# A change to a kernel

A Trainium2 kernel in raw Bass. Each change is traced through the code before it is run; then its result is given, and at the end why.

## The inputs

The reference program's inputs, by name, type and shape:

~~~text
L0_attn_hidden_states: float32 [2, 2048, 1024]
L0_attn_w_qkv: float32 [1536, 1024]
L0_attn_b_qkv: float32 [1536]
L0_attn_w_dense: float32 [1024, 1024]
L0_attn_b_dense: float32 [1024]
L0_ffn_W: float32 [1024, 1024]
L0_ffn_b: float32 [1024]
L0_ffn_A: float32 [1024, 32]
L0_ffn_Bmat: float32 [32, 1024]
L0_ffn_LiMEs: float32 [8, 32]
~~~

## The kernel

This version passes the check below. Parts that the changes do not touch are left out, as marked.

~~~python
from contextlib import ExitStack
import concourse.bass as bass
from concourse import mybir
ALU = mybir.AluOpType
ACT = mybir.ActivationFunctionType
F32 = mybir.dt.float32
F16 = mybir.dt.float16
BF16 = mybir.dt.bfloat16
AX = mybir.AxisListType
RMAX = bass.bass_isa.ReduceOp.max
P = 128
B, S, D = 2, 2048, 1024
KC = D // P
N_KV, QH, HD = 8, 4, 32
HALF = HD // 2
GROUPS = B * N_KV
TG = 512
STEPS = B * S // TG
E, RANK = 8, 32
NQK = N_KV * (QH + 1) * HD
NF = NQK // P
NV = N_KV * HD
NAT = E + RANK
W1N = NQK + NV + NAT
BLK, LOCAL, VERT = 64, 16, 8
NT = S // P
NCH = S // TG
SM_SCALE = 1.0 / HD
ALPHA_OVER_RANK = 16.0 / RANK
WS = 256.0
CS = 256.0
SHIFT = 2048.0
NEG = -1.0e30
LOWEST = -3.0e38
LN_EPS = 1e-5
SCALE_EPS = 1e-6
ONES_ROW = 256.0
PSUM_BANK = 512
STACK = 3 * HD
ZROWS = 3 * RANK + 3
VALUES_AT, SUMS_AT, SUMS_LAG = 1, 3, 1
def is_vertical(block):
    return (block + 1) % VERT == 0
def max_banks(t):
    banks = []
    if 2 * t + 1 < LOCAL:
        start, n = 0, P * (t + 1)
    else:
        start, n = BLK * (2 * t - LOCAL + 2), P * (LOCAL // 2)
    full, rest = n // PSUM_BANK, n % PSUM_BANK
    for seg in range(full):
        for h in range(QH):
            banks.append(dict(t=t, heads=[h], pieces=[(start + seg * PSUM_BANK, PSUM_BANK)], seg=seg,
                              mask="diagonal" if rest == 0 and seg == full - 1 else None))
    if rest:
        per = min(QH, PSUM_BANK // rest)
        for h in range(0, QH, per):
            banks.append(dict(t=t, heads=list(range(h, h + per)), pieces=[(start + full * PSUM_BANK, rest)],
                              seg=full, mask="diagonal"))
    if start > 0:
        oldest = 2 * t - LOCAL + 1
        pieces = [(BLK * oldest, BLK)]
        pieces += [(BLK * j, BLK) for j in range(oldest) if is_vertical(j)]
        banks.append(dict(t=t, heads=list(range(QH)), pieces=pieces, seg=full,
                          mask=None if is_vertical(oldest) else "late queries"))
    return banks
def key_units(c):
    per = TG // BLK
    units = []
    for j in range(min(NT, (c + 1) * TG // P)):
        lo, hi = max(per * c, 2 * j), min(per * c + per - 1, 2 * j + LOCAL)
        if is_vertical(2 * j + 1):
            hi = per * c + per - 1
        if lo > hi:
            continue
        far = max(0, hi - max(lo, 2 * j + LOCAL) + 1)
        units.append((j, lo, hi - lo + 1, 2 * j >= per * c, far))
    return sorted(units, key=lambda u: (-(u[2] == per), u[1], u[2] if u[1] == per * c else -u[2]))
def sum_groups(c):
    units = key_units(c)
    spans = [((lo - c * (TG // BLK)) * BLK, n * BLK) for _, lo, n, _, _ in units]
    groups, i = [], 0
    while i < len(units):
        a, wa = spans[i]
        if i + 1 < len(units):
            b, wb = spans[i + 1]
            start, end = max(a, b), min(a + wa, b + wb)
            if end - start >= 2 * BLK:
                direct = []
                for j, (x, w) in ((i, spans[i]), (i + 1, spans[i + 1])):
                    if x < start:
                        direct.append((j, x, start - x))
                    if x + w > end:
                        direct.append((j, end, x + w - end))
                groups.append(((i, i + 1), (start, end - start), direct))
                i += 2
                continue
        groups.append(((i,), None, [(i, a, wa)]))
        i += 1
    return groups
def max_stream():
    out, due = [], []
    for c in range(NCH):
        for t in range(c * NCH, c * NCH + TG // P):
            for bank in max_banks(t):
                out.append(("bank", bank))
                due = [(n - 1, d) for n, d in due]
                while due and due[0][0] == 0:
                    out.append(("row", due.pop(0)[1]))
        out.append(("fold", c))
        due.append((3, c))
    out += [("row", d) for _, d in due]
    return out
def bank_columns(bank):
    return len(bank["heads"]) * sum(w for _, w in bank["pieces"])
def attention_order():
    maxima = max_stream()
    units = [(c, i, u) for c in range(NCH) for i, u in enumerate(key_units(c))]
    total = sum(bank_columns(m[1]) for m in maxima if m[0] == "bank")
    done, row_at = 0, {}
    for kind, m in maxima:
        if kind == "bank":
            done += bank_columns(m)
        elif kind == "row":
            row_at[m] = done
    begin, at = {}, 0
    span = sum(QH * BLK * u[2] for _, _, u in units)
    for c, i, u in units:
        if i == 0:
            begin[c] = at * total / span
        at += QH * BLK * u[2]
    lead = max(row_at[c] - begin[c] for c in range(NCH)) + 10000
    ahead, done = 0, 0
    while done < lead:
        if maxima[ahead][0] == "bank":
            done += bank_columns(maxima[ahead][1])
        ahead += 1
    stream = [(0, m) for m in maxima[ahead:]] + [(1, m) for m in maxima] + [(2, m) for m in maxima[:ahead]]
    order, pos, taken, at = [], 0, 0, 0
    pending, sums_due = [], []
    for s in range(2):
        for c, i, u in units:
            for h in range(QH):
                if h == VALUES_AT and pending:
                    order += values_of(pending[0], sums_due)
                if h == SUMS_AT and pending:
                    pending.pop(0)
                    order += sums_of(sums_due, SUMS_LAG)
                order.append(("scores", s, c, i, u, h))
                at += BLK * u[2]
                while pos < len(stream) and taken < at * total / span:
                    g, (kind, m) = stream[pos]
                    order.append((kind, g, m))
                    if kind == "bank":
                        taken += bank_columns(m)
                    pos += 1
            pending.append((s, c, i, u))
    while pos < len(stream):
        g, (kind, m) = stream[pos]
        order.append((kind, g, m))
        pos += 1
    order += values_of(pending.pop(0), sums_due) + sums_of(sums_due, 0)
    return with_inversions(order), maxima[:ahead]
def with_inversions(order):
    out, due = [], []
    for o in order:
        out.append(o)
        if o[0] == "bank" and due:
            out.append(due.pop(0))
        elif o[0] == "totals":
            due += [("invert", o[1], o[2], piece) for piece in range(TG // P)] + [("split", o[1], o[2])]
    return out + due
def values_of(unit, sums_due):
    s, c, i, u = unit
    last = i == len(key_units(c)) - 1
    groups = sum_groups(c)
    for n, group in enumerate(groups):
        if group[0][-1] == i:
            sums_due.append([s, c, n, group, n == len(groups) - 1, -1])
    return [("values", s, c, i, u, last)] + ([("context", s, c)] if last else [])
def sums_of(sums_due, lag):
    out = []
    for due in sums_due:
        due[-1] += 1
    while sums_due and sums_due[0][-1] >= lag:
        s, c, n, group, last, _ = sums_due.pop(0)
        out.append(("sums", s, c, n, group, last))
        if last:
            out.append(("totals", s, c))
    return out
def mk_recurrent_d1(nc, x, w1, b_qk, b_v, w_out, b_out, b_ffn, adapter_out, limes, limes_t, rope, consts, out):
    q_parts = nc.dram_tensor("q_parts", [2, GROUPS + 1, P, S], F16).ap()
    k_parts = nc.dram_tensor("k_parts", [2, GROUPS + 1, HD, S], F16).ap()
    xt_parts = nc.dram_tensor("xt_parts", [2, STEPS, P, KC * TG], F16).ap()
    ctx_parts = nc.dram_tensor("ctx_parts", [2, GROUPS, NCH, P, TG], F16).ap()
    v_parts = nc.dram_tensor("v_parts", [GROUPS + 1, P, NT * HD], F32).ap()
    with ExitStack() as whole:
        def keep(name, shape, dt):
            return whole.enter_context(nc.sbuf_tensor(name, shape, dt))
        ident32 = keep("ident32", [P, P], F32)
        ident16 = keep("ident16", [P, P], F16)
        ident_bf = keep("ident_bf", [P, P], BF16)
        pair_odd = keep("pair_odd", [P, P], F32)
        mask_q = keep("mask_q", [P, P], BF16)
        mask_k = keep("mask_k", [P, P], BF16)
        mask_early = keep("mask_early", [P, BLK], BF16)
        mask_late = keep("mask_late", [P, BLK], BF16)
        zstack = keep("zstack", [P, B * S], F16)
        bstack = keep("bstack", [P, D], F16)
        banks = [whole.enter_context(nc.psum_tensor(f"bank{i}", [P, PSUM_BANK], F32)) for i in range(8)]
        with ExitStack() as stage:
            natural = stage.enter_context(nc.sbuf_tensor("natural", [P, B * NT, NAT], F32))
            project(nc, x, w1, b_qk, b_v, rope, consts, q_parts, k_parts, xt_parts, ident32, ident16,
                    ident_bf, pair_odd, mask_q, mask_k, mask_early, mask_late, v_parts, natural, banks)
            route(nc, limes, limes_t, adapter_out, b_ffn, natural, ident32, pair_odd, zstack, bstack, banks)
        with ExitStack() as stage:
            w_hi = stage.enter_context(nc.sbuf_tensor("w_hi", [P, 2 * KC, D], F16))
            w_lo = stage.enter_context(nc.sbuf_tensor("w_lo", [P, 2 * KC, D], F16))
            attend(nc, q_parts, k_parts, v_parts, ctx_parts, w_out, w_hi, w_lo, ident16, ident_bf,
                   mask_q, mask_k, mask_early, mask_late, banks)
            finish(nc, x, xt_parts, ctx_parts, w_hi, w_lo, zstack, bstack, b_out, out, banks)
def project(nc, x, w1, b_qk, b_v, rope, consts, q_parts, k_parts, xt_parts, ident32, ident16,
            ident_bf, pair_odd, mask_q, mask_k, mask_early, mask_late, v_parts, natural, banks):
    WP = P
    pieces = [(c, min(WP, W1N - c)) for c in range(0, W1N, WP)]
    TT = TG // P
    STAGES = 3
    with ExitStack() as ctx:
        def sb(name, shape, dt):
            return ctx.enter_context(nc.sbuf_tensor(name, shape, dt))
        def sem(name):
            return ctx.enter_context(nc.semaphore(name))
# ... lines 233 to 255 left out
        TURN, PROJ = banks[0:2], banks[2:6]
# ... lines 257 to 289 left out
        PADS = 5 * 16
        def wait_xt(eng, r, s):
            eng.wait_ge(xt_lo_done, LO0 + r * 2 * KC + (s + 1) * KC)
        TURN_AT = 2
# ... lines 294 to 314 left out
                    def store_xt(s):
                        sp.wait_ge(xt_lo_done, LO0 + r * 2 * KC + (s + 1) * KC)
                        for part, xt in enumerate((xt_hi, xt_lo)):
                            sp.dma_start(xt_parts[part, r * 2 + s],
                                         xt[s][:, :, :].rearrange("p k t -> p (k t)")).then_inc(xt_stored[s], 16)
# ... lines 320 to 343 left out
        @block.gpsimd
        def _(pool):
            nc.gpsimd.memset(zero16[:, :, :], 0.0)
            nc.gpsimd.memset(zero32[:, :, :], 0.0).then_inc(zeroed, 1)
            pool.sem_inc(rotated_done, RING0)
            with pool.Fori(0, B) as b:
                with pool.Fori(0, 2) as rr:
                    r = b * 2 + rr
                    for s in range(2):
                        for f in range(NF):
                            k = r * 2 * NF + s * NF + f
                            pool.wait_ge(parts_done, RING0 + k + 1)
                            pool.wait_ge(r_lo_done, k + 1)
                            nc.gpsimd.tensor_tensor(rotated[f % 2][:, :], by_cos[f % 2][:, :], by_sin[f % 2][:, :],
                                                    ALU.add).then_inc(rotated_done, 1)
# ... lines 359 to 374 left out
                    def deviate(s):
                        act.wait_ge(moments_done, r * 2 * TT + (s + 1) * TT)
                        nc.scalar.activation(deviation[:, :], moments[:, :, 1], ACT.Sqrt,
                                             bias=eps[:, 0:1]).then_inc(deviation_done, 1)
                    def split_xt(s, k):
                        if k == 0:
                            act.wait_ge(projected, r * 2 * (NF + TT) + (s + 1) * (NF + TT))
                            act.wait_ge(xt_stored[s], STORED0 + 32 * r)
                        act.wait_ge(turned, TURNED0 + r * 2 * KC + s * KC + k + 1)
                        nc.scalar.activation(xt_hi[s][:, k, :], TURN[k % 2][:, :], ACT.Copy).then_inc(xt_hi_done, 1)
                    def split_rotated(s, f):
                        act.wait_ge(rotated_done, RING0 + r * 2 * NF + s * NF + f + 1)
                        act.wait_ge(r_stored[f % 2], 64 + r * 64 * NF + s * 64 * (NF // 2) + 64 * (f // 2))
                        nc.scalar.activation(r_hi[f % 2][:, :], rotated[f % 2][:, :], ACT.Copy).then_inc(r_hi_done, 1)
                    def load_x(s):
                        act.wait_ge(turned, r * 2 * KC + (s + 1) * KC)
                        for t in range(TT):
                            act.dma_start(xin[:, t, :], x_v[r * 2 + s, t]).then_inc(x_loaded[t], 16)
# ... lines 393 to 412 left out
        def _(dve):
# ... lines 414 to 419 left out
            for dst, at, w in ((ident32, 0, P), (ident16, 0, P), (ident_bf, 0, P), (pair_odd, P, P),
                               (mask_q, 2 * P, P), (mask_k, 3 * P, P), (mask_early, 4 * P, BLK),
                               (mask_late, 4 * P + BLK, BLK)):
                nc.vector.tensor_copy(dst[:, :], cpack[:, at:at + w]).then_inc(c_ready, 1)
            for n, (c, w) in enumerate(pieces):
                dve.wait_ge(w_hi_done, n + 1)
# ... lines 426 to 450 left out
                    def split_xt(s, k):
                        dve.wait_ge(xt_hi_done, r * 2 * KC + s * KC + k + 1)
                        nc.vector.tensor_tensor(xt_lo[s][:, k, :], TURN[k % 2][:, :], xt_hi[s][:, k, :],
                                                ALU.subtract).then_inc(xt_lo_done, 1)
                    def split_rotated(s, f):
                        dve.wait_ge(r_hi_done, r * 2 * NF + s * NF + f + 1)
                        nc.vector.tensor_tensor(r_lo[f % 2][:, :], rotated[f % 2][:, :], r_hi[f % 2][:, :],
                                                ALU.subtract).then_inc(r_lo_done, 1)
# ... lines 459 to 494 left out
        def _(pe):
            pe.sem_inc(turned, TURNED0)
            pe.sem_inc(projected, PROJ0)
            pe.wait_ge(c_ready, 8)
            pe.wait_ge(w_lo_done, len(pieces))
            with pe.Fori(0, B) as b:
                with pe.Fori(0, 2) as rr:
                    r = b * 2 + rr
                    def turn(s, k):
                        if k == 0:
                            pe.wait_ge(xn_done, r * 2 * TT + (s + 1) * TT)
                        pe.wait_ge(xt_lo_done, r * 2 * KC + s * KC + k + 1)
                        for t in range(TT):
                            last = nc.tensor.transpose(TURN[k % 2][:, t * P:(t + 1) * P],
                                                       xin[:, t, k * P:(k + 1) * P], ident32[:, :])
                        last.then_inc(turned, 1)
                    for k in range(KC):
                        turn(0, k)
                    for s in range(2):
                        wait_xt(pe, r, s)
                        for i in range(NF + TT):
# ... lines 516 to 522 left out
                            for k in range(KC):
# ... lines 524 to 533 left out
                                for m, (stay, move) in enumerate(pairs):
                                    last = nc.tensor.matmul(dst, stay, move, start=(k == 0 and m == 0),
                                                            stop=(k == KC - 1 and m == 2))
                            last.then_inc(projected, 1)
def route(nc, limes, limes_t, adapter_out, b_ffn, natural, ident32, pair_odd, zstack, bstack, banks):
    NTOK = B * NT
    with ExitStack() as ctx:
        def sb(name, shape, dt):
            return ctx.enter_context(nc.sbuf_tensor(name, shape, dt))
        def sem(name):
            return ctx.enter_context(nc.semaphore(name))
# ... lines 545 to 577 left out
        def _(sp):
            sp.dma_start(lim[:, :], limes).then_inc(loaded, 16)
            sp.dma_start(lim_t[:, :], limes_t).then_inc(loaded, 16)
            sp.dma_start(amat[:, :], adapter_out).then_inc(loaded, 16)
            sp.dma_start(brow[:, :], b_ffn).then_inc(loaded, 16)
            sp.wait_ge(b_steps, 5)
            for i in range(3):
                sp.dma_start(bstack[3 * RANK + i:3 * RANK + i + 1, :], bparts[0:1, i, :]).then_inc(b_placed, 16)
            sp.wait_ge(b_placed, 48)
        @block.tensor
        def _(pe):
            pe.wait_ge(loaded, 64)
            for i in range(STEPS):
                for t in range(TG // P):
                    last = nc.tensor.matmul(banks[i][0:RANK, t * P:(t + 1) * P], natural[:, i * 4 + t, E:NAT],
                                            ident32[:, :], start=(t == 0), stop=(t == 3))
                last.then_inc(pe_step, 1)
            pe.wait_ge(act_step, STEPS)
            for t in range(NTOK):
                last = nc.tensor.matmul(banks[0][:, t * E:(t + 1) * E], z_t[:, t // 4, (t % 4) * P:(t % 4 + 1) * P],
                                        lim_t[:, :], start=(t == 0), stop=(t == NTOK - 1))
            last.then_inc(pe_step, 1)
            pe.wait_ge(dve_step, 2)
            nc.tensor.matmul(banks[1][:, :], pair_odd[:, :], both[:, :, :].rearrange("p a n -> p (a n)"),
                             start=True, stop=True).then_inc(pe_step, 1)
            pe.wait_ge(mixed, 1)
            for i in range(STEPS):
                for t in range(TG // P):
                    last = nc.tensor.matmul(banks[i][0:E, t * P:(t + 1) * P], weights[:, i * 4 + t, :],
                                            ident32[:, :], start=(t == 0), stop=(t == 3))
                last.then_inc(pe_step, 1)
            for i in range(STEPS):
                pe.wait_ge(act_step, STEPS + 3 + i)
# ... lines 611 to 613 left out
        def _(act):
            for i in range(STEPS):
                act.wait_ge(pe_step, i + 1)
                nc.scalar.activation(z_t[:, i, :], banks[i][0:RANK, :], ACT.Copy).then_inc(act_step, 1)
            act.wait_ge(reduced, 1)
            nc.scalar.activation(work[:, :, :], work[:, :, :], ACT.Exp).then_inc(act_step, 1)
            act.wait_ge(reduced, 2)
            nc.scalar.activation(logits[:, :, :], equal[:, :, :], ACT.Exp, scale=-2.0).then_inc(act_step, 1)
            for i in range(STEPS):
                act.wait_ge(pe_step, STEPS + 2 + i + 1)
                nc.scalar.activation(w_t[:, i, :], banks[i][0:E, :], ACT.Copy).then_inc(act_step, 1)
        @block.gpsimd
        def _(pool):
            pool.wait_ge(dve_step, 3)
            nc.gpsimd.partition_all_reduce(top_all[:, :], tops[:, :], P, RMAX).then_inc(zstacked, 1)
        @block.vector
        def _(dve):
            count = [0]
            def step(ins):
                count[0] += 1
                ins.then_inc(b_steps, 1)
                dve.wait_ge(b_steps, count[0])
            def wide(t):
                return t[:, :].unsqueeze(2).to_broadcast([P, NTOK, E])
# ... lines 638 to 671 left out
            step(nc.vector.scalar_tensor_tensor(work[:, :, :].rearrange("p t e -> p (t e)"),
                                                equal[:, :, :].rearrange("p t e -> p (t e)"), -2.0,
                                                probs[:, :, :].rearrange("p t e -> p (t e)"), ALU.mult, ALU.add))
            step(nc.vector.tensor_reduce(m2[:, :], work[:, :, :], AX.X, ALU.max))
            step(nc.vector.tensor_scalar(ties[:, :], ties[:, :], 2.0, None, ALU.is_ge))
            step(nc.vector.tensor_tensor(ties[:, :], ties[:, :], m1[:, :], ALU.mult))
            step(nc.vector.tensor_tensor(m2[:, :], m2[:, :], ties[:, :], ALU.max))
            nc.vector.tensor_tensor(equal[:, :, :], probs[:, :, :], wide(m2), ALU.subtract).then_inc(reduced, 1)
            dve.wait_ge(act_step, STEPS + 2)
            step(nc.vector.tensor_scalar(logits[:, :, :], logits[:, :, :], 1.0, None, ALU.add))
            step(nc.vector.reciprocal(logits[:, :, :], logits[:, :, :]))
            step(nc.vector.tensor_tensor(work[:, :, :], probs[:, :, :], logits[:, :, :], ALU.mult))
            step(nc.vector.tensor_reduce(m1[:, :], work[:, :, :], AX.X, ALU.add))
            step(nc.vector.tensor_scalar(m1[:, :], m1[:, :], 1e-9, None, ALU.add))
            step(nc.vector.reciprocal(m1[:, :], m1[:, :]))
            nc.vector.tensor_tensor(weights[:, :, :], work[:, :, :], wide(m1), ALU.mult).then_inc(mixed, 1)
            for i in range(STEPS):
                dve.wait_ge(pe_step, 2 * STEPS + 2 + i + 1)
                toks = slice(i * TG, (i + 1) * TG)
                step(nc.vector.scalar_tensor_tensor(zp[:, i % 2, :], banks[i][0:RANK, :], ALPHA_OVER_RANK,
                                                    z_t[:, i, :], ALU.mult, ALU.mult))
                step(nc.vector.tensor_copy(zstack[0:RANK, toks], zp[:, i % 2, :]))
                nc.vector.tensor_copy(zstack[2 * RANK:3 * RANK, toks], zp[:, i % 2, :])
                nc.vector.tensor_tensor(zstack[RANK:2 * RANK, toks], zp[:, i % 2, :], zstack[0:RANK, toks], ALU.subtract)
            nc.vector.tensor_copy(m1[:, :], m2[:, :]).then_inc(mixed, 1)
            dve.wait_ge(mixed, 2)
def attend(nc, q_parts, k_parts, v_parts, ctx_parts, w_out, w_hi, w_lo, ident16, ident_bf,
           mask_q, mask_k, mask_early, mask_late, banks):
    order, lead = attention_order()
    UNITS = len([1 for o in order if o[0] == "values"])
    BANKS = len([1 for o in order if o[0] in ("bank", "row")])
    LEAD_BANKS = len([1 for k, _ in lead if k in ("bank", "row")])
    LEAD_ROWS = len([1 for k, _ in lead if k == "row"])
    LEAD_FOLDS = len([1 for k, _ in lead if k == "fold"])
    MAXRING, SCORERING, PROBRING, ADDRING = 3, 3, 5, 2
    SUMS = [o for o in order if o[0] == "sums"]
    ADDS = [o for o in SUMS if o[4][1] is not None]
    STEPS2 = GROUPS // 2
    with ExitStack() as ctx:
        def sb(name, shape, dt):
            return ctx.enter_context(nc.sbuf_tensor(name, shape, dt))
        def sem(name):
            return ctx.enter_context(nc.semaphore(name))
        q_stack = [sb(f"q_stack{i}", [STACK + 1, QH, S], F16) for i in range(2)]
        k_stack = [sb(f"k_stack{i}", [STACK + 1, S], F16) for i in range(2)]
        v_slot = [sb(f"v_slot{i}", [P, NT, HD], F32) for i in range(2)]
        ones = sb("ones", [P, HD], F32)
        partial = [sb(f"partial{i}", [P, NCH, 3, QH * (TG // P)], F32) for i in range(2)]
        top = [sb(f"top{i}", [P, NCH, QH * (TG // P)], F32) for i in range(2)]
        shift = [sb(f"shift{i}", [P, NCH, QH * (TG // P)], F16) for i in range(2)]
        shift_row = [sb(f"shift_row{i}", [QH * (TG // P), P], F16) for i in range(2)]
        probs = [sb(f"probs{i}", [P, QH, TG], F32) for i in range(PROBRING)]
        pair = [sb(f"pair{i}", [P, QH, TG], F32) for i in range(ADDRING)]
        total = [sb(f"total{i}", [P, TG], F32) for i in range(2)]
        context = [sb(f"context{i}", [P, TG], F32) for i in range(2)]
        scaled = sb("scaled", [P, TG], F32)
        c_hi = [sb(f"c_hi{i}", [P, TG], F16) for i in range(2)]
        c_lo = [sb(f"c_lo{i}", [P, TG], F16) for i in range(2)]
        wst = sb("wst", [P, D], F32)
        MAXB, SCOREB, CTXB, SUMB = banks[0:3], banks[3:6], banks[6], banks[7]
        qk_loaded = [sem(f"qk_loaded{i}") for i in range(2)]
        set_up = sem("set_up")
# ... lines 734 to 738 left out
        score_full = sem("score_full")
        prob_done = sem("prob_done")
# ... lines 741 to 752 left out
        TILES = TG // P
        MAX0 = MAXRING
        PROB0 = SCORERING
        VAL0 = PROBRING
        CTX0 = 2
        PLACED = 16 * QH
        ROW0 = PLACED
        ONE0 = 1
        def group_of(r, g):
            return r * 2 + g
        def load_group(eng, slot, n):
            q = q_stack[slot]
            k = k_stack[slot]
            for row, part in enumerate((0, 1, 0)):
                for a in range(2):
                    at = row * HD + a * HALF
                    eng.dma_start(q[at:at + HALF, :, :],
                                  q_parts[part, n, a * QH * HALF:(a + 1) * QH * HALF, :].rearrange("(h r) t -> r h t", r=HALF)
                                  ).then_inc(qk_loaded[slot], 16)
            for row, part in enumerate((0, 0, 1)):
                eng.dma_start(k[row * HD:(row + 1) * HD, :], k_parts[part, n]).then_inc(qk_loaded[slot], 16)
            eng.dma_start(v_slot[slot][:, :, :].rearrange("p t d -> p (t d)"), v_parts[n]).then_inc(qk_loaded[slot], 16)
        LOADS = 10 * 16
        def unit_end(s, c):
            return sum(len(key_units(i)) for i in range(NCH)) * s + sum(len(key_units(i)) for i in range(c + 1))
        def prob_slot(unit):
            return unit % PROBRING
        def first_unit(s, c):
            return unit_end(s, c) - len(key_units(c))
        def sums_before(s, c):
            return len([1 for o in SUMS if (o[1], o[2]) < (s, c)])
        def freed_by(unit):
            adds = sums = 0
            before = unit - PROBRING
            a = 0
            for n, (_, s, c, _, (members, added, direct), _) in enumerate(SUMS):
                a += added is not None
                if before >= 0 and before in [first_unit(s, c) + m for m in members]:
                    if added is not None:
                        adds = a
                    if before in [first_unit(s, c) + m for m, _, _ in direct]:
                        sums = n + 1
            return adds, sums
        block = ctx.enter_context(nc.Block())
        @block.sync
        def _(sp):
            w_v = w_out.rearrange("(m p) d -> m p d", p=P)
            def load_weights(r, i):
                sp.wait_ge(wst_lo, ONE0 + 2 * r + i)
                sp.dma_start(wst[:, :], w_v[r * 2 + i]).then_inc(wst_loaded, 16)
            def store(r, s, c):
                k = (s * NCH + c) % 2
                sp.wait_ge(c_lo_done, CTX0 + r * 2 * NCH + s * NCH + c + 1)
                for part, half in enumerate((c_hi, c_lo)):
                    sp.dma_start(ctx_parts[part, group_of(r, s), c], half[k][:, :]).then_inc(c_stored[k], 16)
            def place_row(r, k, n, c, slot):
                sp.wait_ge(max_read, MAX0 + r * BANKS + k + 1)
                for h in range(QH):
                    sp.dma_start(q_stack[slot][STACK:STACK + 1, h, c * TG:(c + 1) * TG],
                                 shift_row[n % 2][h * TILES:(h + 1) * TILES, :]).then_inc(row_placed[n % 2], 16)
# ... lines 813 to 819 left out
            with sp.Fori(0, STEPS2) as r:
                sp.wait_ge(values_done, VAL0 + r * UNITS)
                load_group(sp, 1, r * 2 + 1)
                load_weights(r, 0)
                k, n = LEAD_BANKS, LEAD_ROWS
                for o in order:
# ... lines 826 to 834 left out
                    if o[0] == "context":
# ... lines 836 to 838 left out
                        if (s, c) == (0, NCH - 1):
                            sp.wait_ge(values_done, VAL0 + r * UNITS + UNITS // 2)
                            load_group(sp, 0, r * 2 + 2)
                store(r, 1, NCH - 1)
# ... lines 843 to 847 left out
        @block.gpsimd
        def _(pool):
            for i in range(2):
                nc.gpsimd.memset(k_stack[i][STACK:STACK + 1, :], SHIFT).then_inc(set_up, 1)
# ... lines 852 to 854 left out
            pool.sem_inc(c_stored[1], 32)
            def split(r, s, c):
                k = (s * NCH + c) % 2
                n = r * 2 * NCH + s * NCH + c + 1
                pool.wait_ge(context_out, CTX0 + n)
                pool.wait_ge(c_stored[k], 32 + r * 32 * NCH + 32 * ((s * NCH + c) // 2))
                pool.wait_ge(c_lo_done, CTX0 + n - 1)
                pool.wait_ge(inverted, r * 2 * NCH * TILES + (s * NCH + c + 1) * TILES)
                nc.gpsimd.tensor_tensor(c_hi[k][:, :], context[k][:, :], total[k][:, :], ALU.mult)
                nc.gpsimd.tensor_tensor(scaled[:, :], context[k][:, :], total[k][:, :], ALU.mult).then_inc(scaled_done, 1)
                pool.wait_ge(scaled_done, n)
                nc.gpsimd.tensor_tensor(c_lo[k][:, :], scaled[:, :], c_hi[k][:, :],
                                        ALU.subtract).then_inc(c_lo_done, 1)
            def add(r, a):
                _, s, c, n, (members, (start, width), _), _ = ADDS[a]
                at = [(key_units(c)[m][1] - c * (TG // BLK)) * BLK for m in members]
                units = [first_unit(s, c) + m for m in members]
                pool.wait_ge(prob_done, PROB0 + r * QH * UNITS + (units[1] + 1) * QH)
                pool.wait_ge(summed, ONE0 + r * len(SUMS) + (SUMS.index(ADDS[a - ADDRING]) + 1 if a >= ADDRING else 0))
                first, second = (probs[prob_slot(u)][:, :, start - x:start - x + width] for u, x in zip(units, at))
                nc.gpsimd.tensor_tensor(pair[a % ADDRING][:, :, 0:width], first, second, ALU.add).then_inc(pair_added, 1)
            with pool.Fori(0, STEPS2) as r:
                a = unit = 0
# ... lines 878 to 888 left out
        def _(act):
# ... lines 890 to 892 left out
            with act.Fori(0, STEPS2) as r:
                k = 0
                unit = -1
                for o in order:
                    if o[0] == "scores":
                        _, s, c, i, (j, lo, n, diagonal, far), h = o
                        if h == 0:
                            unit += 1
                            act.wait_ge(values_done, r * UNITS + max(unit + 1, VAL0))
                            adds, sums = freed_by(unit)
                            if adds or unit < PROBRING:
                                act.wait_ge(pair_added, ONE0 + r * len(ADDS) + adds)
                            if sums or unit < PROBRING:
                                act.wait_ge(summed, ONE0 + r * len(SUMS) + sums)
                        act.wait_ge(score_full, r * QH * UNITS + k + 1)
                        nc.scalar.activation(probs[prob_slot(unit)][:, h, 0:BLK * n], SCOREB[k % SCORERING][:, 0:BLK * n],
                                             ACT.Exp, scale=SM_SCALE).then_inc(prob_done, 1)
                        k += 1
                    elif o[0] == "context":
                        _, s, c = o
                        q = s * NCH + c
                        act.wait_ge(values_done, VAL0 + r * UNITS + unit_end(s, c))
                        act.wait_ge(c_lo_done, r * 2 * NCH + q + 1)
                        nc.scalar.activation(context[q % 2][:, :], CTXB[:, :], ACT.Copy).then_inc(context_out, 1)
                        if q in (1, 5):
                            i = q // 4
# ... lines 919 to 921 left out
                    elif o[0] == "totals":
                        _, s, c = o
                        q = s * NCH + c
                        act.wait_ge(summed, ONE0 + r * len(SUMS) + sums_before(s, c) + len(sum_groups(c)))
                        act.wait_ge(c_lo_done, r * 2 * NCH + q + 1)
                        nc.scalar.activation(total[q % 2][:, :], SUMB[:, :], ACT.Copy,
                                             scale=1.0 / CS).then_inc(total_out, 1)
        @block.vector
        def _(dve):
# ... lines 931 to 936 left out
            def take(r, k, bank, slot):
                t, c = bank["t"], bank["t"] // TILES
                heads = bank["heads"]
                w = sum(x for _, x in bank["pieces"])
                dve.wait_ge(max_full, r * BANKS + k + 1)
                dst = partial[slot][:, c, bank["seg"], heads[0] * TILES + t % TILES:heads[-1] * TILES + t % TILES + 1:TILES]
                src = MAXB[k % MAXRING][:, 0:len(heads) * w].rearrange("p (h w) -> p h w", w=w)
                nc.vector.tensor_reduce(dst, src, AX.X, ALU.max).then_inc(max_read, 1)
            def fold(r, k, c, slot, n):
                dve.wait_ge(max_read, MAX0 + r * BANKS + k)
                nc.vector.tensor_reduce(top[slot][:, c, :], partial[slot][:, c, :, :].rearrange("p s n -> p n s"),
                                        AX.X, ALU.max).then_inc(folded, 1)
                dve.wait_ge(folded, r * 2 * NCH + n + 1)
                nc.vector.tensor_scalar(shift[slot][:, c, :], top[slot][:, c, :], -1.0 / SHIFT, None,
                                        ALU.mult).then_inc(shift_done, 1)
            def row(r, k, n):
                dve.wait_ge(max_full, r * BANKS + k + 1)
                dve.wait_ge(row_placed[n % 2], PLACED * (NCH * r + n // 2) + ROW0)
                nc.vector.tensor_copy(shift_row[n % 2][:, :], MAXB[k % MAXRING][0:QH * TILES, 0:P]).then_inc(max_read, 1)
            dve.sem_inc(row_placed[0], ROW0)
            dve.sem_inc(row_placed[1], ROW0)
# ... lines 958 to 969 left out
            with dve.Fori(0, STEPS2) as r:
                k, n, f = LEAD_BANKS, LEAD_ROWS, LEAD_FOLDS
                for o in order:
# ... lines 973 to 982 left out
                    elif o[0] == "invert":
# ... lines 984 to 986 left out
                        if piece == 0:
                            dve.wait_ge(total_out, ONE0 + r * 2 * NCH + q + 1)
                        nc.vector.reciprocal(total[q % 2][:, now], total[q % 2][:, now]).then_inc(inverted, 1)
                        if piece == 0 and q in (1, 5):
                            i = q // 4
# ... lines 992 to 995 left out
        def _(pe):
# ... lines 997 to 999 left out
            def wait_max_bank(r, k):
                if isinstance(r, int):
                    if k >= MAXRING:
                        pe.wait_ge(max_read, k + 1)
                else:
                    pe.wait_ge(max_read, r * BANKS + max(k + 1, LEAD_BANKS + MAX0))
            def max_bank(r, k, bank, slot):
                dst = MAXB[k % MAXRING]
# ... lines 1008 to 1025 left out
                for m, (o, a, b) in enumerate(mms):
                    last = nc.tensor.matmul(o, a, b, start=(m == 0), stop=(m == len(mms) - 1), skip_group_check=True)
                last.then_inc(max_full, 1)
            def max_row(r, k, n, c, slot):
                wait_max_bank(r, k)
                pe.wait_ge(shift_done, r * 2 * NCH + n + 1)
                nc.tensor.matmul(MAXB[k % MAXRING][0:QH * TILES, 0:P], shift[slot][:, c, :], ident16[:, :], start=True,
                                 stop=True).then_inc(max_full, 1)
            def scores(r, k, s, u, h):
                j, lo, n, diagonal, far = u
                dst = SCOREB[k % SCORERING]
                pe.wait_ge(prob_done, r * QH * UNITS + max(k + 1, PROB0))
                mms = [(dst[:, 0:BLK * n], k_stack[s][:, j * P:(j + 1) * P], q_stack[s][:, h, lo * BLK:(lo + n) * BLK])]
                if diagonal:
                    mms.append((dst[:, 0:P], ident_bf[:, :], mask_k[:, :]))
                if far:
                    mms.append((dst[:, BLK * (n - far):BLK * n].rearrange("p (a w) -> p a w", w=BLK), ident_bf[:, :],
                                mask_early[:, :].unsqueeze(1).to_broadcast([P, far, BLK])))
                for m, (o, a, b) in enumerate(mms):
                    last = nc.tensor.matmul(o, a, b, start=(m == 0), stop=(m == len(mms) - 1), skip_group_check=True)
                last.then_inc(score_full, 1)
            def products(r, unit, s, c, i, u, last_of_chunk):
                j, lo, n, diagonal, far = u
                at = (lo - c * (TG // BLK)) * BLK
                pe.wait_ge(prob_done, PROB0 + r * QH * UNITS + (unit + 1) * QH)
                if i == 0:
                    pe.wait_ge(context_out, CTX0 + r * 2 * NCH + s * NCH + c)
                for h in range(QH):
                    last = nc.tensor.matmul(CTXB[h * HD:(h + 1) * HD, at:at + BLK * n], v_slot[s][:, j, :],
                                            probs[prob_slot(unit)][:, h, 0:BLK * n], start=(i == 0),
                                            stop=last_of_chunk, skip_group_check=True, tile_position=(0, h * HD))
                last.then_inc(values_done, 1)
            def sums(r, a, s, c, n, group, last_of_chunk):
                members, added, direct = group
                if n == 0:
                    pe.wait_ge(total_out, ONE0 + r * 2 * NCH + s * NCH + c)
                if added is not None:
                    pe.wait_ge(pair_added, ONE0 + r * len(ADDS) + a + 1)
                pieces = [] if added is None else [(pair[a % ADDRING], 0, *added)]
                for m, start, width in direct:
                    at = (key_units(c)[m][1] - c * (TG // BLK)) * BLK
                    pieces.append((probs[prob_slot(first_unit(s, c) + m)], start - at, start, width))
                for x, (src, at, start, width) in enumerate(pieces):
                    for h in range(QH):
                        last = nc.tensor.matmul(SUMB[h * HD:(h + 1) * HD, start:start + width], ones[:, :],
                                                src[:, h, at:at + width], start=(n == 0 and x == 0),
                                                stop=last_of_chunk and x == len(pieces) - 1,
                                                skip_group_check=True, tile_position=(0, h * HD))
                last.then_inc(summed, 1)
            pe.wait_ge(qk_loaded[0], LOADS)
            k = n = 0
            for kind, m in lead:
                if kind == "bank":
                    max_bank(0, k, m, 0)
                    k += 1
                elif kind == "row":
                    max_row(0, k, n, m, 0)
                    k += 1
                    n += 1
            with pe.Fori(0, STEPS2) as r:
                k, n = LEAD_BANKS, LEAD_ROWS
                kk = 0
                unit = a = 0
                seen = set()
                for o in order:
                    if o[0] == "bank":
                        if o[1] > 0 and o[1] not in seen:
                            seen.add(o[1])
                            pe.wait_ge(qk_loaded[o[1] % 2], LOADS * r + (LOADS if o[1] == 1 else 2 * LOADS))
                        max_bank(r, k, o[2], o[1] % 2)
                        k += 1
# ... lines 1097 to 1115 left out
def finish(nc, x, xt_parts, ctx_parts, w_hi, w_lo, zstack, bstack, b_out, out, banks):
    TT, NH = TG // P, D // PSUM_BANK
    PAIRS = TT * NH
    with ExitStack() as ctx:
        def sb(name, shape, dt):
            return ctx.enter_context(nc.sbuf_tensor(name, shape, dt))
        def sem(name):
            return ctx.enter_context(nc.semaphore(name))
# ... lines 1124 to 1131 left out
        GATEB, DENSEB = banks[0:4], banks[4:8]
# ... lines 1133 to 1144 left out
        LOADS = 16 * (2 + 2 * N_KV)
# ... lines 1146 to 1163 left out
        @block.gpsimd
        def _(pool):
            pool.sem_inc(result_done, RESULTS0)
            with pool.Fori(0, STEPS // 2) as r:
                for n in range(2 * PAIRS):
                    s, t, half = n // PAIRS, n % PAIRS // NH, n % NH
                    if n % PAIRS == 0:
                        pool.wait_ge(xres_loaded[s], 16 * r + 16)
                    pool.wait_ge(stored[n % 2], 16 + r * 16 * PAIRS + 16 * (n // 2))
                    pool.wait_ge(gated_done, RING2 + r * 2 * PAIRS + n + 1)
                    nc.gpsimd.tensor_tensor(result[n % 2][:, :], gated[n % 2][:, :],
                                            xres[s][:, t, half * PSUM_BANK:(half + 1) * PSUM_BANK],
                                            ALU.add).then_inc(result_done, 1)
# ... lines 1177 to 1183 left out
                def store(n):
                    act.wait_ge(result_done, RESULTS0 + r * 2 * PAIRS + n + 1)
                    s, t, half = n // PAIRS, n % PAIRS // NH, n % NH
                    act.dma_start(o_v[r * 2 + s, t][:, half * PSUM_BANK:(half + 1) * PSUM_BANK],
                                  result[n % 2][:, :]).then_inc(stored[n % 2], 16)
# ... lines 1189 to 1216 left out
        def _(pe):
            pe.sem_inc(dense_full, FULL0)
            with pe.Fori(0, STEPS // 2) as r:
                for n in range(2 * PAIRS):
# ... lines 1221 to 1233 left out
                    for k in range(KC):
                        for m, (part, w) in enumerate(((0, w_hi), (0, w_lo), (1, w_hi))):
                            last = nc.tensor.matmul(DENSEB[n % 4][:, :], ct[s][part][:, k, toks], w[:, k, cols],
                                                    start=(k == 0 and m == 0), stop=(k == KC - 1 and m == 2))
                    last.then_inc(dense_full, 1)
def kernel(L0_attn_hidden_states, L0_attn_w_qkv, L0_attn_b_qkv, L0_attn_w_dense, L0_attn_b_dense,
           L0_ffn_W, L0_ffn_b, L0_ffn_A, L0_ffn_Bmat, L0_ffn_LiMEs):
# ... lines 1241 to 1258 left out
    rope = np.stack([np.tile(cos, (2 * QH, 1)), np.concatenate([np.tile(sin, (QH, 1)), np.tile(-sin, (QH, 1))])], axis=1)
# ... lines 1260 to 1280 left out
    args = [nc.dram_tensor(name, a.shape, F32, kind="ExternalInput").ap() for name, a in arrays.items()]
    out = nc.dram_tensor("out", (B * S, D), F32, kind="ExternalOutput").ap()
# ... lines 1283 to 1286 left out
~~~

## The check

Each version is built for the chip and then run in the instruction-level simulator with its race detector on. The run must end, and the outputs must be finite and agree with the reference within bounds. A version can fail by a data race, a semaphore race, a deadlock, NaN or inf, wrong values, a read of memory that it has not written, or a refusal by the build. The simulator fills memory that was never written with NaN and refuses most reads of bytes that still belong to an earlier tile.

## Change 1, to the kernel above

~~~diff
--- before.py
+++ after.py
@@ -38,7 +38,8 @@
 PSUM_BANK = 512
 STACK = 3 * HD
 ZROWS = 3 * RANK + 3
-VALUES_AT, SUMS_AT, SUMS_LAG = 1, 3, 1
+MAXRING, SCORERING, PROBRING, ADDRING = 3, 3, 5, 2
+HOP, PLACING, LEAD, PACE_SLACK = 180.0, 4000.0, 10000, 0
 def is_vertical(block):
     return (block + 1) % VERT == 0
 def max_banks(t):
@@ -113,6 +114,24 @@
     return out
 def bank_columns(bank):
     return len(bank["heads"]) * sum(w for _, w in bank["pieces"])
+def work_of(kind, item):
+    if kind == "bank":
+        columns = bank_columns(item)
+        return 0.42 * columns + (56 if item["mask"] else 0) + 20, 1.04 * columns + 70
+    if kind == "row":
+        return 60, 150
+    if kind == "fold":
+        return 0, 250
+    if kind == "scores":
+        _, _, n, diagonal, far = item
+        return 27 * n + 27 * far + (56 if diagonal else 0), 54 * n + 60
+    if kind == "values":
+        return 117 * item[2], 0
+    if kind == "sums":
+        _, added, direct = item
+        added = added[1] if added else 0
+        return 1.83 * (added + sum(w for _, _, w in direct)), 9.0 * added + 80
+    raise ValueError(kind)
 def attention_order():
     maxima = max_stream()
     units = [(c, i, u) for c in range(NCH) for i, u in enumerate(key_units(c))]
@@ -129,65 +148,119 @@
         if i == 0:
             begin[c] = at * total / span
         at += QH * BLK * u[2]
-    lead = max(row_at[c] - begin[c] for c in range(NCH)) + 10000
+    lead = max(row_at[c] - begin[c] for c in range(NCH)) + LEAD
     ahead, done = 0, 0
     while done < lead:
         if maxima[ahead][0] == "bank":
             done += bank_columns(maxima[ahead][1])
         ahead += 1
     stream = [(0, m) for m in maxima[ahead:]] + [(1, m) for m in maxima] + [(2, m) for m in maxima[:ahead]]
-    order, pos, taken, at = [], 0, 0, 0
-    pending, sums_due = [], []
-    for s in range(2):
-        for c, i, u in units:
-            for h in range(QH):
-                if h == VALUES_AT and pending:
-                    order += values_of(pending[0], sums_due)
-                if h == SUMS_AT and pending:
-                    pending.pop(0)
-                    order += sums_of(sums_due, SUMS_LAG)
-                order.append(("scores", s, c, i, u, h))
-                at += BLK * u[2]
-                while pos < len(stream) and taken < at * total / span:
-                    g, (kind, m) = stream[pos]
-                    order.append((kind, g, m))
-                    if kind == "bank":
-                        taken += bank_columns(m)
-                    pos += 1
-            pending.append((s, c, i, u))
-    while pos < len(stream):
-        g, (kind, m) = stream[pos]
-        order.append((kind, g, m))
-        pos += 1
-    order += values_of(pending.pop(0), sums_due) + sums_of(sums_due, 0)
-    return with_inversions(order), maxima[:ahead]
-def with_inversions(order):
-    out, due = [], []
-    for o in order:
-        out.append(o)
-        if o[0] == "bank" and due:
-            out.append(due.pop(0))
-        elif o[0] == "totals":
-            due += [("invert", o[1], o[2], piece) for piece in range(TG // P)] + [("split", o[1], o[2])]
-    return out + due
-def values_of(unit, sums_due):
-    s, c, i, u = unit
-    last = i == len(key_units(c)) - 1
-    groups = sum_groups(c)
-    for n, group in enumerate(groups):
-        if group[0][-1] == i:
-            sums_due.append([s, c, n, group, n == len(groups) - 1, -1])
-    return [("values", s, c, i, u, last)] + ([("context", s, c)] if last else [])
-def sums_of(sums_due, lag):
-    out = []
-    for due in sums_due:
-        due[-1] += 1
-    while sums_due and sums_due[0][-1] >= lag:
-        s, c, n, group, last, _ = sums_due.pop(0)
-        out.append(("sums", s, c, n, group, last))
-        if last:
-            out.append(("totals", s, c))
-    return out
+    scores = [(s, c, i, u, h) for s in range(2) for c, i, u in units for h in range(QH)]
+    order, inversions = [], []
+    pe = act = dve = pool = 0.0
+    read, exps, unit_exps = [0.0] * MAXRING, [0.0] * SCORERING, {}
+    values, sums, free = [], [], {}
+    placed, shifted = {}, {}
+    pos = at = taken = 0
+    n_scores = n_values = n_adds = 0
+    unit_at = {(s, c, i): n for n, (s, c, i) in
+               enumerate((s, c, i) for s in range(2) for c, i, _ in units)}
+    add_free, out_at = [0.0] * ADDRING, [0.0, 0.0]
+    while at < len(scores) or pos < len(stream) or values or sums:
+        options = []
+        if at < len(scores):
+            s, c, i, u, h = scores[at]
+            ready = max(exps[-SCORERING], free.get(unit_at[s, c, i] - PROBRING, 0.0) - 700)
+            blocked = any(m == ("row", c) and g == s for g, m in stream[pos:])
+            ready = max(ready, placed.get((s, c), 0.0))
+            pace = n_scores * total / span + PACE_SLACK
+            before = unit_at[s, c, i] - PROBRING
+            blocked = blocked or before >= n_values or any(
+                before == unit_at[x[1], x[2], m] for x in sums for m in x[4][0])
+            if not blocked:
+                options.append((ready, 2 if taken >= pace - PACE_SLACK else 3, "scores"))
+        if pos < len(stream):
+            g, (kind, m) = stream[pos]
+            ready = read[-MAXRING] if kind != "fold" else 0.0
+            if kind == "row":
+                ready = max(ready, shifted[g, m])
+            options.append((ready, 3 if n_scores * total / span <= taken else 2, "max"))
+        if values:
+            options.append((values[0][0], 1, "values"))
+        if sums:
+            options.append((sums[0][0], 0, "sums"))
+        now = [o for o in options if o[0] <= pe]
+        ready, _, kind = min(now, key=lambda o: (o[1], o[0])) if now else min(options, key=lambda o: (o[0], o[1]))
+        pe = max(pe, ready)
+        if kind == "scores":
+            mine, next_one = work_of("scores", u)
+            pe += mine
+            act = max(act, pe + HOP) + next_one
+            exps.append(act + HOP)
+            order.append(("scores", s, c, i, u, h))
+            at += 1
+            n_scores += BLK * u[2]
+            if h == QH - 1:
+                unit_exps[s, c, i] = act + HOP
+                values.append((act + HOP, s, c, i, u))
+                for n, group in enumerate(sum_groups(c)):
+                    if group[0][-1] == i:
+                        wait = max(unit_exps[s, c, i], pool, add_free[-ADDRING])
+                        if group[1] is not None:
+                            pool = wait + work_of("sums", group)[1]
+                            for m in group[0]:
+                                free[unit_at[s, c, m]] = pool + HOP
+                        sums.append((pool + HOP if group[1] is not None else act + HOP, s, c, n, group))
+                        if group[1] is not None:
+                            add_free.append(pool + 3000)
+        elif kind == "max":
+            g, (kind, m) = stream[pos]
+            pos += 1
+            mine, next_one = work_of(kind, m)
+            pe += mine
+            order.append((kind, g, m))
+            dve = max(dve, pe + HOP) + next_one
+            if kind == "fold":
+                shifted[g, m] = dve + HOP
+                continue
+            read.append(dve + HOP)
+            if kind == "bank":
+                taken += bank_columns(m)
+            else:
+                placed[g, m] = dve + PLACING
+            if inversions:
+                o = inversions.pop(0)
+                order.append(o)
+                if o[0] == "invert":
+                    dve += 870
+                else:
+                    pool = max(pool, dve) + 3500
+        elif kind == "values":
+            _, s, c, i, u = values.pop(0)
+            pe = max(pe, out_at[0] if i == 0 else 0.0) + work_of("values", u)[0]
+            n_values += 1
+            k = unit_at[s, c, i]
+            free[k] = max(free.get(k, 0.0), pe + HOP)
+            last = i == len(key_units(c)) - 1
+            order.append(("values", s, c, i, u, last))
+            if last:
+                order.append(("context", s, c))
+                act = max(act, pe + HOP) + 480
+                out_at[0] = act + HOP
+        else:
+            _, s, c, n, group = sums.pop(0)
+            pe = max(pe, out_at[1] if n == 0 else 0.0) + work_of("sums", group)[0]
+            for m, _, _ in group[2]:
+                k = unit_at[s, c, m]
+                free[k] = max(free.get(k, 0.0), pe + HOP)
+            last = n == len(sum_groups(c)) - 1
+            order.append(("sums", s, c, n, group, last))
+            if last:
+                order.append(("totals", s, c))
+                act = max(act, pe + HOP) + 480
+                out_at[1] = act + HOP
+                inversions += [("invert", s, c, piece) for piece in range(TG // P)] + [("split", s, c)]
+    return order + inversions, maxima[:ahead]
 def mk_recurrent_d1(nc, x, w1, b_qk, b_v, w_out, b_out, b_ffn, adapter_out, limes, limes_t, rope, consts, out):
     q_parts = nc.dram_tensor("q_parts", [2, GROUPS + 1, P, S], F16).ap()
     k_parts = nc.dram_tensor("k_parts", [2, GROUPS + 1, HD, S], F16).ap()
@@ -703,7 +776,6 @@
     LEAD_BANKS = len([1 for k, _ in lead if k in ("bank", "row")])
     LEAD_ROWS = len([1 for k, _ in lead if k == "row"])
     LEAD_FOLDS = len([1 for k, _ in lead if k == "fold"])
-    MAXRING, SCORERING, PROBRING, ADDRING = 3, 3, 5, 2
     SUMS = [o for o in order if o[0] == "sums"]
     ADDS = [o for o in SUMS if o[4][1] is not None]
     STEPS2 = GROUPS // 2
@@ -1059,6 +1131,8 @@
                 members, added, direct = group
                 if n == 0:
                     pe.wait_ge(total_out, ONE0 + r * 2 * NCH + s * NCH + c)
+                if direct:
+                    pe.wait_ge(prob_done, PROB0 + r * QH * UNITS + (first_unit(s, c) + members[-1] + 1) * QH)
                 if added is not None:
                     pe.wait_ge(pair_added, ONE0 + r * len(ADDS) + a + 1)
                 pieces = [] if added is None else [(pair[a % ADDRING], 0, *added)]
~~~

### Trace

1. The hunks, in diff order.
   - Constants: `VALUES_AT, SUMS_AT, SUMS_LAG` go. `MAXRING, SCORERING, PROBRING, ADDRING = 3, 3, 5, 2` becomes global, and `HOP, PLACING, LEAD, PACE_SLACK` arrive.
   - `work_of` is new and returns cost estimates.
   - `attention_order` becomes a simulated list scheduler. `with_inversions`, `values_of` and `sums_of` go.
   - `attend` loses its local ring constants, whose values are the same.
   - `sums` on the Tensor engine gains a `prob_done` wait when `direct` is non-empty.
   - No buffer, bank or shape changes. Only the order of the instructions and that one wait do.

2. Does the Python run? `work_of("scores", u)` unpacks five fields, and `u` has five. `work_of("sums", group)` unpacks three, and a group has three. `"values"` reads `item[2]`, the block count. `exps`, `read` and `add_free` start with enough zeros for their negative indices. The generator's own `g, m` do not leak. The left-out lines might name a removed constant; no printed line does.

3. `ready = max(ready, shifted[g, m])` has no default. Could a fold fall in the lead while its row does not?
   - Columns per chunk are 5120, 13312, 17408 and 18432, total 54272.
   - A row follows its fold by three 512-column banks, the last row directly, so rows stand at 6656, 19968, 37376 and 54272.
   - The units' blocks per chunk are 20, 52, 69 and 77, total 218, so `begin` is 0, 4979, 17925 and 35102.
   - The largest difference is 19451, and with `LEAD` it is 29451.
   - After t = 9 the sum is 27136. Five more banks of t = 10 reach 29696.
   - The lead therefore holds folds 0 and 1 and rows 0 and 1, while fold 2 and row 2 are both in the stream. For g = 1 and g = 2 the stream starts at the first bank. No key is missing.

4. Ring counts. Banks are 11 + 27 + 36 + 36 = 110 plus 4 rows, so `BANKS` = 228, a multiple of 3, and `MAXB[k % MAXRING]` stays continuous over the trips. Units are 4 + 8 + 12 + 13 = 37, so `UNITS` = 74. 74 % 5 = 4, so the probs slots restart at 0 each trip. For unit < 5, `max(unit + 1, VAL0)` and the zero-extra waits on `pair_added` and `summed` demand the whole earlier trip. Scores have 296 % 3 = 2, and `max(k + 1, PROB0)` does the same there.

5. Is probs overwritten too early? Unit 5 writes slot 0, and Scalar waits for `values_done` of 6 = VAL0 + 1, so unit 0 is consumed. Unit 40 waits for 41, so unit 35 is consumed; unit 73 needs unit 68. `freed_by` is recomputed from the new `SUMS`. `sums` is popped from the front and filled in group order, so the counts are monotone. Closed by `act.wait_ge(summed, ...)` and `act.wait_ge(pair_added, ...)`.

6. Can such a wait point forward in the order and hang? Scores of unit u are withheld while `before >= n_values`, and while any pending sums entry has `before` as a member. If `before` is the first of a pair, its partner is `before + 1`, whose four scores are already emitted, so the group is in the list or done. Every such wait points to an earlier item. When scores are blocked, `values`, `sums` or a maximum still offers an option, so the Python loop ends too.

7. Sums may now precede the values of the same unit. A direct-only group becomes ready at the same `act + HOP` as the values and has priority 0. The old order had the `prob_done` wait in `products` ahead of it; here that cover is lost. The new line `PROB0 + r * QH * UNITS + (first_unit(s, c) + members[-1] + 1) * QH` covers it. For unit 0 in trip 0 it asks 3 + 4 = 7, exactly four activations beyond the initial 3. For a pair, `members[-1]` is the later unit, and Scalar increments in unit order. A group with no direct piece reads only `pair`, after `pair_added`. Closed.

8. CTXB and SUMB. Values stay first-in first-out, and the next chunk's `i == 0` waits for `context_out`. Sums stay first-in first-out, and `n == 0` waits for `total_out`. The start flags sit on the same first matmuls as before, since the group order within a chunk is unchanged. Interleaving the two streams touches different banks, whose written bits the Trainium skill (PSUM) describes as cleared per bank and quadrant.

9. Inversions. `totals` queues four inverts and a split, and each later bank or row emits one; what remains comes at the end. Scalar's `totals` q waits for `c_lo_done` of q + 1, that is split q − 2. Could split q − 2 come after it? That needs fewer than five maxima over a whole intervening chunk.
   - Tightest case: totals 3 to context 5, with 4 + 8 units between. Those carry 72 of 218 blocks, about 17900 columns of maxima by pace, or some 35 banks.
   - At the tail the queue may hold q = 6 and 7, and totals 7 needs only split 5. That would break only if the stream ended before or soon after totals 5.
   - The modelled vector work per half is about 80 µs against about 90 µs for Tensor, so maxima cannot run that far ahead.

10. Group loads. Bank g = 2 waits for `qk_loaded[0]`, which the sync queue starts after the 37th values. A g = 2 bank ordered before that context would hang. Reaching g = 2 takes the rest of g = 0 (24576 columns) and all 54272 of g = 1, against 54272 of pace at the halfway point. The surplus needed is about 24600 columns, roughly 25 µs of modelled vector work ahead of pace. Maxima get priority 3 once they are ahead, and the `read[-MAXRING]` limit holds them. Not expected.

11. Overwriting q_stack[0]: the last s = 0 scores are withheld until row 3 of g = 0 is emitted, and that row follows all g = 0 banks. `values_done` of `UNITS // 2` therefore implies that those reads are over. Slot 1 is guarded by `VAL0 + r * UNITS` at the trip's start.

12. Rows. `scores` is withheld until `("row", c)` for its s has left the stream. Vector's row n waits for row n − 2 to be placed, so the two-deep `shift_row` and its counter cannot be met by a later row's DMAs. The Tensor wait for the row is in left-out lines.

13. Pool's placement of `add` and `split` is left out. If adds follow `sums` entries, every wait points backward. If they follow the second member's values, an added group's sums are modelled ready at least 80 + 9·128 ns after the scores, so those values normally come first. The weight staging at q = 1 and 5 is partly unseen too; invert (0, 1) has 12 units of slack before context (0, 2).

14. Weighing. No ring, count or guard was found broken. The riskiest new access is the direct read of `probs` in `sums` ahead of `products`, and the added `pe.wait_ge(prob_done, ...)` closes it. The residual risk is a hang through a badly paced order or the unseen Pool lines. The forecast is a pass.

Verdict before the run: it passes the check (chance of passing: 82 in 100).

### Result

The version passed the check.

## Why change 1 passed

A near version failed with a data race:

~~~text
RaceCondition: Single-core race (core 0)
WRITE(probs1) without proper synchronization with prior op READ(probs1) which is PE instruction #3801, but this WRITE is only synchronized with PE instructions through #3790.
Prior Instruction I-8251 :  PE Matmult out=[dt.float32@bank7_set+32768:[[512, 32], [1, 64]]] in=[dt.float32@probs1_set+1024:[[2048, 128], [1, 64]], dt.float32@ones_set:[[32, 128], [1, 32]]] start_tensor_calc=False stop_tensor_calc=False tile_size=(128, 32) tile_position=(0, 64) 
[cut]
~~~

From that version to this one:

~~~diff
--- before.py
+++ after.py
@@ -1132,4 +1132,6 @@
                 if n == 0:
                     pe.wait_ge(total_out, ONE0 + r * 2 * NCH + s * NCH + c)
+                if direct:
+                    pe.wait_ge(prob_done, PROB0 + r * QH * UNITS + (first_unit(s, c) + members[-1] + 1) * QH)
                 if added is not None:
                     pe.wait_ge(pair_added, ONE0 + r * len(ADDS) + a + 1)
~~~

The riskiest place is a `sums` group with only direct pieces. The new scheduler makes it ready at `act + HOP`, like the unit's values, but at priority 0 against 1. Tensor can therefore meet the sums before `products`, whose `prob_done` wait used to come first, and no `pair_added` wait applies.

The near version differs only by lacking `if direct:` and its `pe.wait_ge(prob_done, ...)`. Its message names a Tensor read of `probs1` into bank7 (`SUMB`), 64 columns wide, at `tile_position=(0, 64)`, so head 2. Among direct-only groups, a 64-column piece at column 0 belongs to units 18, 31, 55 and 68. Only 31 % 5 = 1, so this is s = 0, c = 3.

The racing write is likely that unit's own exponential, since the write for unit 36, the next in the slot, is held by `freed_by`. The read could thus run before its data exists. The added wait asks for all four activations of the group's last member. Scalar issues them in unit order, so earlier members are covered too.

The deciding rule, from the message and the code, is that, with no barrier between the two, a read on one engine needs a wait that covers the other engine's write. The remaining ring waits follow the regenerated order through `freed_by` and `SUMS`, and the scheduler withholds scores until their slot's consumers have been emitted.

On a chip. No chip run of this version is shown, and a pass in the simulator leaves that open.

The trace in hindsight. The forecast was right. Step 7 decided it: it found that direct-only sums can precede the values, that the wait in `products` no longer covers them, and that the new line does.

Step 9 has one false number: "about 90 µs for Tensor". By `work_of`, a half is 28.6 for maxima, 29.1 for scores, 25.5 for values and 14.5 for sums, about 98 µs. The vector figure of about 80 holds. Step 7's example fits no group: unit 0 belongs to the pair (0, 1), so the first such wait in trip 0 asks for 3 + 8 = 11, not 7. Step 10's "roughly 25 µs" leaves out the 70 ns per bank; by `work_of` about 24600 columns cost about 29 µs on Vector, which only widens the margin.

Steps 9 and 10 argued from estimated pace that no inversion or group load is ordered too late; the passing run settles those for this order. Steps 12 and 13 left the Tensor row wait and the Pool placement of `add` and `split` to left-out lines; the pass settles them in the simulator only.

To carry over. When a reordering lets one consumer of a buffer run before another on the same engine, check whether the earlier one relied on the later one's wait, and look first at cases with no other wait, such as groups with only direct pieces.
